# A change to a kernel

A Trainium2 kernel in raw Bass. Each change is traced through the code before it is run; then its result is given, and at the end why.

## The inputs

From the reference program:

~~~python
kernel_name = 'mk_gnn_preln_d1_gnn_r32_a978c8'
~~~

The reference program's inputs, by name, type and shape:

~~~text
x: float32 [3125, 64]
src: int32 [100000]
dst: int32 [100000]
edge_attr_64: float32 [100000, 64]
L0_gnn_enc_node_w: float32 [64, 64]
L0_gnn_enc_node_b: float32 [64]
L0_gnn_enc_edge_w: float32 [64, 64]
L0_gnn_enc_edge_b: float32 [64]
L0_gnn_ln_g: float32 [4, 64]
L0_gnn_ln_b: float32 [4, 64]
L0_gnn_mlp1_w: float32 [4, 64, 128]
L0_gnn_mlp1_b: float32 [4, 128]
L0_gnn_mlp_ln_g: float32 [4, 128]
L0_gnn_mlp_ln_b: float32 [4, 128]
L0_gnn_mlp2_w: float32 [4, 128, 64]
L0_gnn_mlp2_b: float32 [4, 64]
L0_gnn_t: float32 [4]
~~~

## The kernel

This version passes the check below. Parts that the changes do not touch are left out, as marked.

~~~python
import concourse.bass as bass
from concourse import mybir
from contextlib import ExitStack
F32 = mybir.dt.float32
BF16 = mybir.dt.bfloat16
I32 = mybir.dt.int32
U32 = mybir.dt.uint32
ALU = mybir.AluOpType
ACT = mybir.ActivationFunctionType
AX = mybir.AxisListType
N, H, E, L = 3125, 64, 100000, 4
H2 = 2 * H
# ... lines 13 to 15 left out
P = 128
SUB = 4
CH = P * SUB
NCH = 98
HALF = NCH * CH
HALF_AT = E - HALF
# ... lines 22 to 25 left out
NP, NK = 125, 25
# ... lines 27 to 32 left out
ECOLS = E // NP
HB = 10
NHB = ECOLS // HB
assert NHB % 2 == 0 and NHB * HB == ECOLS and NHB <= NCH - 4
SB = 500
NSB = E // SB
# ... lines 39 to 44 stand in the diff
        ctx.enter_context(nc.allow_non_contiguous_dma(reason="columns of parameters"))
        def sb(name, shape, dt=F32):
            return ctx.enter_context(nc.sbuf_tensor(name, shape, dt))
        def pb(name, shape, dt=F32):
            return ctx.enter_context(nc.psum_tensor(name, shape, dt))
        def sem(name):
            return ctx.enter_context(nc.semaphore(name))
# ... lines 52 to 64 stand in the diff
        t_all = sb("t_all", [P, L])
        enc_wb = sb("enc_wb", [H + 1, H])
        w1b = sb("w1b", [H + 1, L, H2])
        w2_all = sb("w2_all", [H2, L, H])
# ... lines 69 to 71 left out
        zero_row = sb("zero_row", [1, 2 * H])
        lng_all = sb("lng_all", [NP, L, H])
        lnb_all = sb("lnb_all", [NP, L, H])
        t_now = sb("t_now", [P, 1])
        w1_now = sb("w1_now", [H + 1, H2])
        w2_now = sb("w2_now", [H2, H])
        g1_now = sb("g1_now", [H2, 1])
# ... lines 79 to 95 stand in the diff
        rex = sb("rex", [P, CH])
        M = two("M", [P, CH + 1])
        S = two("S", [P, CH])
        W = two("W", [P, CH])
        sw_out = two("sw_out", [P, 2, SUB, 2, H])
# ... lines 101 to 123 left out
        fall_sb = sb("fall_sb", [NCH, 2, CH], BF16)
# ... lines 125 to 127 left out
        hi_b = sb("hi_b", [NP, ECOLS], BF16)
        lo_b = sb("lo_b", [NP, ECOLS], BF16)
        count_i = sb("count_i", [NP, NP], I32)
        count_b = sb("count_b", [NP, NP], BF16)
        hot_hi = two("hot_hi", [NP, HB, NP], BF16)
        hot_lo = two("hot_lo", [NP, HB, NK], BF16)
        hist = sb("hist", [NP, NK])
        hist_sum = sb("hist_sum", [NP, 1])
# ... lines 136 to 138 left out
        seam_col = sb("seam_col", [NP, 1])
        seam_row = sb("seam_row", [1, 4])
        seam_dst = sb("seam_dst", [H, 2], I32)
        drops = sb("drops", [NCH, 2, CH])
        drop_col = sb("drop_col", [NCH, 1])
        drop_flag = sb("drop_flag", [1, 1])
        unsorted_i = sb("unsorted_i", [1, 1], I32)
# ... lines 146 to 156 stand in the diff
        row_count = sb("row_count", [NP, 1])
        rank_row = sb("rank_row", [1, SB], I32)
        rank_cols = sb("rank_cols", [NP, ECOLS], I32)
        src_cols = sb("src_cols", [NP, ECOLS], I32)
# ... lines 161 to 164 left out
        zeros_b = sb("zeros_b", [NP, NP], BF16)
# ... lines 166 to 169 left out
        pA = pb("pA", [P, CH])
        pH = pb("pH", [P, CH])
        pX = [pb(f"pX{s}", [P, CH]) for s in range(2)]
        pR = [pb(f"pR{s}", [P, CH]) for s in range(2)]
        pT = [pb(f"pT{s}", [P, CH]) for s in range(2)]
        par_in = sem("par_in")
        dst_in = sem("dst_in")
# ... lines 177 to 183 stand in the diff
        block_in, block_seen, rank_summed, rank_mm, rank_ready, rank_stored, rank_base, rank_base_mm = (
            sem(n) for n in ("block_in", "block_seen", "rank_summed", "rank_mm", "rank_ready", "rank_stored", "rank_base", "rank_base_mm"))
        cols_in, move_in, move_ready, moved, move_free, resorted_in = (
            sem(n) for n in ("cols_in", "move_in", "move_ready", "moved", "move_free", "resorted_in"))
# ... lines 188 to 200 stand in the diff
        m_done = sem("m_done")
        d_done = sem("d_done")
        du_done = sem("du_done")
        ex_done = sem("ex_done")
        rex_done = sem("rex_done")
        sw_done = sem("sw_done")
        back_tp = sem("back_tp")
        back_sb = sem("back_sb")
# ... lines 209 to 223 left out
        sp_passed, pool_passed, pe_passed = (sem(f"{n}_passed") for n in ("sp", "pool", "pe"))
        N_PAR = 2 + 9 + 4 + 2
        def done(turn):
            return turn + (1 + PRE)
        def value(engine, v):
            return v if isinstance(v, int) else engine.snap(v)
        def edge_rows(ap, h, first):
            return ap[bass.ds(first, CH), :].rearrange("(p t) c -> p t c", t=SUB)
        block = ctx.enter_context(nc.Block())
        @block.sync
        def _(sp):
            sp.dma_start(x_in[:, :, :], x.rearrange("(p k) c -> p k c", k=NK)).then_inc(x_loaded, 16)
            def load_windows(table, signal):
                for h in range(2):
                    first = h * HALF_AT
                    sp.dma_start(dst_win[:, h, 1:], table[first:first + HALF].rearrange("(q j) -> q j", j=CH)).then_inc(signal, 16)
# ... lines 240 to 246 stand in the diff
            with sp.If(unsorted != 0):
                sp.sem_inc(rank_stored, 16)
# ... lines 249 to 260 left out
                sp.dma_start(src_cols[:, :], src.rearrange("(p c) -> p c", c=ECOLS)).then_inc(cols_in, 16)
                with sp.Fori(0, ECOLS) as c:
                    sp.wait_ge(move_free, c + 1)
# ... lines 264 to 331 stand in the diff
                q = value(sp, l * (NCH // 2))
                for s in range(2):
                    sp.wait_ge(sw_stored[s], q * 32 + 32 * (NCH // 2 + 1))
                    sp.wait_ge(m_stored[s], q * 16 + 16 * (NCH // 2 + 1))
                sp.sem_inc(sp_passed, 1)
                sp.dma_start(seam_m[:, 1:2], max_cols[:, bass.ds(seam_at, 1)]).then_inc(seam_in, 16)
                seam_row_ap = sw_rows[bass.ds(seam_at + HALF, 1), :].rearrange("o (s c) -> c (o s)", s=2)
                sp.dma_start(seam_sw1[:, :], seam_row_ap).then_inc(seam_in, 16)
                sp.wait_ge(seam_done, l + 1)
                sp.dma_start(sw_rows[bass.ds(seam_at + HALF, 1), :].rearrange("o (s c) -> c (o s)", s=2),
                             seam_sw[:, :]).then_inc(seam_stored, 16)
# ... lines 343 to 371 stand in the diff
            unsorted = pool.value_load(unsorted_i[0:1, 0:1], min_val=0, max_val=1)
            with pool.If(unsorted != 0):
                pool.sem_inc(move_free, 1)
                with pool.Fori(0, ECOLS) as c:
                    pool.wait_ge(move_in, c * 16 + 16)
                    pool.wait_ge(move_ready, c + 1)
                    pool.sem_inc(pool_passed, 1)
                    for table, rows in ((attr_sorted, move_attr), (src_sorted, move_src), (dst_sorted, move_dst)):
                        pool.indirect_dma_start(table, bass.IndirectOffsetOnAxis(move_rank[:, :].bitcast(U32), 0),
# ... lines 381 to 400 stand in the diff
                    for k in range(k0, k0 + w):
# ... lines 402 to 408 stand in the diff
        def _(act):
            for h in range(2):
                rows = slice(h * H, h * H + H)
                act.dma_start(edge_b2[rows, :], edge_b[:, None]).then_inc(par_in, 16)
            act.dma_start(t_all[:, :], t[None, :].to_broadcast([P, L])).then_inc(par_in, 16)
# ... lines 414 to 436 left out
            act.sem_inc(r_done, PRE)
            act.sem_inc(u_done, PRE)
            act.sem_inc(ex_done, PRE)
            act.sem_inc(back_sb, 2 * PRE)
            act.sem_inc(node_t_sb, PRE)
# ... lines 442 to 485 stand in the diff
                def to_sb(j):
                    act.wait_ge(node_tp, done(G0 + j))
                    act.wait_ge(y_mm, done(G0 + (j - 2)))
                    w = GROUPS[j][1]
                    act.activation(node_t[j % 2][0:H, 0:w * NP], (pA, pH)[j % 2][0:H, 0:w * NP], ACT.Copy).then_inc(node_t_sb, 1)
# ... lines 491 to 519 left out
                for j in range(NG + 1):
# ... lines 521 to 524 left out
                    if j + 2 < NG:
# ... lines 526 to 532 stand in the diff
        def _(pe):
            pe.wait_ge(consts, 8)
# ... lines 535 to 555 left out
            with pe.If(unsorted != 0):
                pe.wait_ge(rank_base, 1)
                pe.matmul(pH[0:NP, 0:1], below[:, :], row_count[:, :], start=True, stop=True).then_inc(rank_base_mm, 1)
                with pe.Fori(0, NSB) as b:
                    pe.wait_ge(rank_summed, b + 1)
                    pe.matmul(pT[0][0:1, 0:SB], ones_col[:, :], rank_part[:, :], start=True, stop=True).then_inc(rank_mm, 1)
            pe.sem_inc(attr_tp, PRE)
            pe.sem_inc(x_mm, PRE)
            pe.sem_inc(back_tp, 2 * PRE)
            pe.sem_inc(node_tp, PRE)
# ... lines 566 to 631 stand in the diff
                    pe.wait_ge(agg_done, done(G0 + j))
                    pe.wait_ge(node_t_sb, done(G0 + (j - 2)))
                    pe.sem_inc(pe_passed, 1)
                    for k in range(w):
                        last = pe.transpose((pA, pH)[j % 2][0:H, k * NP:(k + 1) * NP], agg[j % 2][:, k, :], ident[0:NP, 0:NP])
# ... lines 637 to 677 left out
        def _(dve):
# ... lines 679 to 709 left out
            for j, (k0, w) in enumerate(GROUPS):
                dve.wait_ge(enc_mm, j + 1)
                last = v.tensor_copy(z[:, k0:k0 + w, :], pX[j % 2][0:NP, 0:w * H].rearrange("p (k c) -> p k c", c=H))
                last.then_inc(enc_out, 1)
                if j == 0:
                    dve.wait_ge(order_tp, 1)
                    v.tensor_reduce(drop_flag[:, :], pT[0][0:1, 0:NCH], AX.X, ALU.max)
                    dve.drain()
# ... lines 718 to 724 stand in the diff
                v.memset(S[s][:, :], 0.0)
                v.memset(W[s][:, :], 0.0)
            dve.wait_ge(order_known, 1)
            unsorted = dve.value_load(unsorted_i[0:1, 0:1], min_val=0, max_val=1)
            with dve.If(unsorted != 0):
# ... lines 730 to 754 left out
                with dve.Fori(0, NSB) as b:
# ... lines 756 to 772 left out
                    v.tensor_copy(rank_row[:, :], pT[0][0:1, 0:SB]).then_inc(rank_ready, 1)
                dve.wait_ge(cols_in, 48)
                with dve.Fori(0, ECOLS) as c:
                    dve.wait_ge(move_free, c + 1)
# ... lines 777 to 788 stand in the diff
            v.tensor_scalar(seam_fall[:, :], seam_fall[:, :], FAR, None, ALU.mult)
# ... lines 790 to 810 left out
            def layer(l, first_layer=False):
# ... lines 812 to 817 left out
                v.tensor_copy(lng_now[:, :], lng_all[:, one, :].rearrange("p o n -> p (o n)"))
# ... lines 819 to 865 stand in the diff
                    v.tensor_reduce(hist_sum[:, :], hist[:, :], AX.X, ALU.add).then_inc(cum_step, 1)
                    v.memset(scr[:, :], 0.0)
# ... lines 868 to 873 stand in the diff
                    dve.drain()
                    v.tensor_scalar(scr[:, :], cum[:, :], float(HALF_AT), 1e9, ALU.is_le, ALU.mult)
# ... lines 876 to 887 left out
                    v.tensor_tensor(scr[:, :], scr[:, :], has_edges[:, :], ALU.mult)
                    dve.drain()
# ... lines 890 to 908 stand in the diff
                v.tensor_tensor(seam_m[:, 0:1], M[last_s][0:H, CUT_COL + 1:CUT_COL + 2], seam_fall[:, :], ALU.add)
# ... lines 910 to 999 left out
~~~

## The check

Each version is built for the chip and then run in the instruction-level simulator with its race detector on. The run must end, and the outputs must be finite and agree with the reference within bounds. A version can fail by a data race, a semaphore race, a deadlock, NaN or inf, wrong values, a read of memory that it has not written, or a refusal by the build. The simulator fills memory that was never written with NaN and refuses most reads of bytes that still belong to an earlier tile. The race detector takes semaphore waits and drains, with what follows from them, as order. Queue order serves between TensorE's matmuls and transposes, except in the row-tile case below; on another engine it does not order a compute instruction's write after an earlier compute instruction's read, whatever the distance. It also counts as data races, when nothing orders them, two engines on one PSUM bank and 32-partition quadrant, reads included; two matmuls from different row tiles of one tiling mode into one bank and quadrant; and two Pool instructions in which different Q7 cores both read or both write the same 16 partitions, the cores being counted from each operand's start partition. A wait on an engine's compute instruction covers its earlier compute instructions. Most reads of SBUF or PSUM bytes last written under another tensor's name are refused, padding included.

## Change 1, to the kernel above

~~~diff
--- before.py
+++ after.py
@@ -39,6 +39,12 @@
 assert NSB * SB == E
 EMPTY_ROW = 2 * HALF
 PRE = 2
+RING = 7
+USES = NCH // RING
+assert USES * RING == NCH
+AHEAD = RING - 1
+HOT_AT = 2
+assert HOT_AT + NHB + 4 < NCH
 def program(nc, x, src, dst, attr, enc_w, enc_b, edge_w, edge_b, ln_g, ln_b, w1, b1, g1, bb1, w2, b2, t, out):
     ctx = ExitStack()
     with ctx:
@@ -52,13 +58,13 @@
         z_rows = nc.dram_tensor("z_rows", (N, H), F32, kind="Internal").ap()
         sw_rows = nc.dram_tensor("sw_rows", (2 * HALF + 1, 2 * H), F32, kind="Internal").ap()
         max_cols = nc.dram_tensor("max_cols", (H, HALF), F32, kind="Internal").ap()
-        fall_rows = nc.dram_tensor("fall_rows", (2, HALF), BF16, kind="Internal").ap()
+        e_cols = nc.dram_tensor("e_cols", (NCH, P, CH), F32, kind="Internal").ap()
         rank_of = nc.dram_tensor("rank_of", (E,), I32, kind="Internal").ap()
         src_sorted = nc.dram_tensor("src_sorted", (E, 1), I32, kind="Internal").ap()
         dst_sorted = nc.dram_tensor("dst_sorted", (E, 1), I32, kind="Internal").ap()
         attr_sorted = nc.dram_tensor("attr_sorted", (E, H), F32, kind="Internal").ap()
         ident = sb("ident", [P, P])
-        half_sel = sb("half_sel", [2, P], BF16)
+        chunk_sel = sb("chunk_sel", [NCH, NCH], BF16)
         below = sb("below", [NP, NP])
         edge_w2 = sb("edge_w2", [P, P])
         edge_b2 = sb("edge_b2", [P, 1])
@@ -79,17 +85,18 @@
         bb1_now = sb("bb1_now", [H2, 1])
         lng_now = sb("lng_now", [NP, H])
         lnb_now = sb("lnb_now", [NP, H])
-        idx_in = [sb(f"idx_in{s}", [P, 2, SUB], I32) for s in range(2)]
+        src_win = sb("src_win", [NCH, 2, CH], I32)
+        idx_all = sb("idx_all", [P, 2, SUB, NCH], I32)
         row_idx = sb("row_idx", [NP, NK], I32)
         has_edges = sb("has_edges", [NP, NK])
         seam_end = sb("seam_end", [1, 1], I32)
         seam_fall = sb("seam_fall", [H, 1])
         def two(name, shape, dt=F32):
             return [sb(f"{name}{s}", shape, dt) for s in range(2)]
-        attr_in = two("attr_in", [P, SUB, 2, H])
-        fall_in = two("fall_in", [2, CH], BF16)
-        zsrc = two("zsrc", [P, SUB, 2, H])
-        attr_t = two("attr_t", [P, CH])
+        attr_in = two("attr_in", [P, 2, SUB, H])
+        attr_t = sb("attr_t", [P, CH])
+        e_in = [sb(f"e_in{b}", [P, CH]) for b in range(RING)]
+        zsrc = [sb(f"zsrc{b}", [P, SUB, 2, H]) for b in range(RING)]
         r = two("r", [P, CH])
         du = two("du", [P, 2, CH])
         ex = two("ex", [P, 2, CH])
@@ -146,11 +153,11 @@
         node_i = sb("node_i", [NP, NK], I32)
         node_f = sb("node_f", [NP, NK])
         dst_all = sb("dst_all", [NP, SB], I32)
-        dst_all_f = sb("dst_all_f", [NP, SB])
-        is_node = sb("is_node", [NP, SB])
-        nth = sb("nth", [NP, SB])
-        rank_part = sb("rank_part", [NP, SB])
-        no_add = sb("no_add", [NP, SB])
+        dst_all_f = e_in[0][0:NP, 0:SB]
+        is_node = e_in[1][0:NP, 0:SB]
+        nth = e_in[2][0:NP, 0:SB]
+        rank_part = e_in[3][0:NP, 0:SB]
+        no_add = e_in[4][0:NP, 0:SB]
         ones_col = sb("ones_col", [NP, 1])
         block_count = sb("block_count", [NP, NK])
         next_rank = sb("next_rank", [NP, NK])
@@ -177,7 +184,8 @@
         x_loaded = sem("x_loaded")
         consts = sem("consts")
         dve_consts = sem("dve_consts")
-        fall_ready, fall_stored = sem("fall_ready"), sem("fall_stored")
+        fall_ready, zero_stored = sem("fall_ready"), sem("zero_stored")
+        src_in, src_f_ready, idx_tp, idx_ready = (sem(n) for n in ("src_in", "src_f_ready", "idx_tp", "idx_ready"))
         hot_ready, hot_used, hist_done, cum_step, cum_mm = (sem(n) for n in ("hot_ready", "hot_used", "hist_done", "cum_step", "cum_mm"))
         seam_known = sem("seam_known")
         order_step, order_tp, order_known = sem("order_step"), sem("order_tp"), sem("order_known")
@@ -188,13 +196,16 @@
         enc_in, enc_tp, enc_sb, enc_mm, enc_out = (sem(n) for n in ("enc_in", "enc_tp", "enc_sb", "enc_mm", "enc_out"))
         z_ready, z_stored = sem("z_ready"), sem("z_stored")
         layer_par = sem("layer_par")
-        idx_loaded = [sem(f"idx_loaded{s}") for s in range(2)]
-        loads = [sem(f"loads{s}") for s in range(2)]
-        gathered = [sem(f"gathered{s}") for s in range(2)]
+        attr_loaded = [sem(f"attr_loaded{s}") for s in range(2)]
+        e_loaded = [sem(f"e_loaded{b}") for b in range(RING)]
+        e_stored = [sem(f"e_stored{b}") for b in range(RING)]
+        gathered = [sem(f"gathered{b}") for b in range(RING)]
         m_stored = [sem(f"m_stored{s}") for s in range(2)]
         sw_stored = [sem(f"sw_stored{s}") for s in range(2)]
         attr_tp = sem("attr_tp")
         attr_sb = sem("attr_sb")
+        e_mm = sem("e_mm")
+        e_ready = sem("e_ready")
         x_mm = sem("x_mm")
         r_done = sem("r_done")
         u_done = sem("u_done")
@@ -240,7 +251,11 @@
                     tail = table[first:first + HALF - CH].rearrange("(q j) -> q j", j=CH)
                     sp.dma_start(dst_win[1:NCH, h, 0:1], tail[:, CH - 1:CH]).then_inc(signal, 16)
                 sp.dma_start(seam_dst[:, :], table[HALF_AT - 1:HALF_AT + 1][None, :].to_broadcast([H, 2])).then_inc(signal, 16)
+            def load_src(table, signal):
+                for h in range(2):
+                    sp.dma_start(src_win[:, h, :], table[h * HALF_AT:h * HALF_AT + HALF].rearrange("(q j) -> q j", j=CH)).then_inc(signal, 16)
             load_windows(dst, dst_in)
+            load_src(src, src_in)
             sp.dma_start(dst_cols[:, :], dst.rearrange("(p c) -> p c", c=ECOLS)).then_inc(cols_in, 16)
             sp.wait_ge(order_known, 1)
             unsorted = sp.value_load(unsorted_i[0:1, 0:1], min_val=0, max_val=1)
@@ -264,68 +279,61 @@
                     sp.sem_inc(sp_passed, 1)
                     sp.dma_start(move_attr[:, :], attr.rearrange("(p c) h -> p c h", c=ECOLS)[:, bass.ds(c, 1), :].rearrange("p o h -> p (o h)")).then_inc(move_in, 16)
                 sp.wait_ge(move_free, ECOLS + 1)
+                sp.wait_ge(src_in, 32)
                 load_windows(dst_sorted.rearrange("e o -> (e o)"), resorted_in)
-            def load(first_edge, s):
-                with sp.If(unsorted != 0):
-                    for h in range(2):
-                        sp.dma_start(attr_in[s][:, :, h, :], edge_rows(attr_sorted, h, first_edge + h * HALF_AT)).then_inc(loads[s], 16)
-                with sp.Else():
-                    for h in range(2):
-                        sp.dma_start(attr_in[s][:, :, h, :], edge_rows(attr, h, first_edge + h * HALF_AT)).then_inc(loads[s], 16)
-                sp.dma_start(fall_in[s][:, :], fall_rows[:, bass.ds(first_edge, CH)]).then_inc(loads[s], 16)
-            def load_idx(first_edge, s):
-                def load_from(table):
-                    for h in range(2):
-                        sp.dma_start(idx_in[s][:, h, :], table[bass.ds(first_edge + h * HALF_AT, CH)].rearrange("(p t) -> p t", t=SUB)).then_inc(idx_loaded[s], 16)
-                with sp.If(unsorted != 0):
-                    load_from(src_sorted.rearrange("e o -> (e o)"))
-                with sp.Else():
-                    load_from(src)
-            def store_m(first_edge, s, g):
-                sp.wait_ge(m_done, done(g))
-                sp.sem_inc(sp_passed, 1)
-                sp.dma_start(max_cols[:, bass.ds(first_edge, CH)], M[s][H:P, 1:CH + 1]).then_inc(m_stored[s], 16)
-            def store_sw(first_edge, s, g):
-                sp.wait_ge(back_sb, 2 * g + 2 * (1 + PRE))
-                for h in range(2):
-                    sp.dma_start(edge_rows(sw_rows, h, first_edge + h * HALF).rearrange("p t c -> p (t c)"),
-                                 sw_out[s][:, h, :, :, :].rearrange("p t s c -> p (t s c)")).then_inc(sw_stored[s], 16)
+                load_src(src_sorted.rearrange("e o -> (e o)"), resorted_in)
             for s in range(2):
                 sp.sem_inc(m_stored[s], 16)
                 sp.sem_inc(sw_stored[s], 32)
-                load_idx(s * CH, s)
+            def load_attr(table, c):
+                for h in range(2):
+                    sp.dma_start(attr_in[c % 2][:, h, :, :], edge_rows(table, h, h * HALF_AT + c * CH)).then_inc(attr_loaded[c % 2], 16)
+            def load_e(c):
+                sp.dma_start(e_in[c % RING][:, :], e_cols[c, :, :]).then_inc(e_loaded[c % RING], 16)
+            def store_m(g0, c):
+                sp.wait_ge(m_done, done(g0 + c))
+                sp.dma_start(max_cols[:, c * CH:(c + 1) * CH], M[c % 2][H:P, 1:CH + 1]).then_inc(m_stored[c % 2], 16)
+            def store_sw(g0, c):
+                sp.wait_ge(back_sb, 2 * g0 + 2 * (c + 1 + PRE))
+                for h in range(2):
+                    sp.dma_start(edge_rows(sw_rows, h, c * CH + h * HALF).rearrange("p t c -> p (t c)"),
+                                 sw_out[c % 2][:, h, :, :, :].rearrange("p t s c -> p (t s c)")).then_inc(sw_stored[c % 2], 16)
+            def first_layer(table):
+                for c in range(2):
+                    load_attr(table, c)
+                for c in range(NCH):
+                    if c + 2 < NCH:
+                        sp.wait_ge(attr_tp, done(c))
+                        load_attr(table, c + 2)
+                    sp.wait_ge(e_ready, c + 1)
+                    sp.dma_start(e_cols[c, :, :], e_in[c % RING][:, :]).then_inc(e_stored[c % RING], 16)
+                    if c >= 1:
+                        store_m(0, c - 1)
+                    if c >= 2:
+                        store_sw(0, c - 2)
+                for c in range(AHEAD):
+                    sp.wait_ge(e_stored[c], 16 * USES)
+                    sp.wait_ge(x_mm, done(NCH - RING + c))
+                    load_e(c)
             sp.wait_ge(z_ready, 1)
             sp.dma_start(z_rows.rearrange("(p k) c -> p k c", k=NK), z[:, :, :]).then_inc(z_stored, 16)
-            sp.wait_ge(fall_ready, 1)
-            for h in range(2):
-                sp.dma_start(fall_rows[h, :].rearrange("(q j) -> q j", j=CH), fall_sb[:, h, :]).then_inc(fall_stored, 16)
-            sp.dma_start(sw_rows[EMPTY_ROW:EMPTY_ROW + 1, :], zero_row[:, :]).then_inc(fall_stored, 16)
-            sp.wait_ge(fall_stored, 48)
-            for s in range(2):
-                load(s * CH, s)
-            def layer(l, seam_at):
-                def step(first, g, q, s, load_at=None, sw=True):
-                    at = first + 2 * CH if load_at is None else load_at
-                    sp.wait_ge(gathered[s], q * 128 + 128)
-                    sp.sem_inc(sp_passed, 1)
-                    load_idx(at, s)
-                    sp.wait_ge(attr_tp, done(g))
-                    sp.sem_inc(sp_passed, 1)
-                    load(at, s)
-                    store_m(first, s, g)
-                    if sw:
-                        store_sw(first - 3 * CH, 1 - s, g - 3)
-                g0, q0 = value(sp, l * NCH), value(sp, l * (NCH // 2))
-                for c in range(4):
-                    step(c * CH, g0 + c, q0 + c // 2, c % 2, sw=c >= 3)
-                with sp.Fori(2, NCH // 2 - 1) as i:
-                    first, g, q = sp.snap(i * (2 * CH)), sp.snap(g0 + i * 2), sp.snap(q0 + i)
-                    for s in range(2):
-                        step(first + s * CH, g + s, q, s)
+            sp.dma_start(sw_rows[EMPTY_ROW:EMPTY_ROW + 1, :], zero_row[:, :]).then_inc(zero_stored, 16)
+            with sp.If(unsorted != 0):
+                first_layer(attr_sorted)
+            with sp.Else():
+                first_layer(attr)
+            def next_layer(g0):
+                for c in range(NCH):
+                    sp.wait_ge(x_mm, done(g0 + (c - 1)))
+                    load_e((c + AHEAD) % NCH)
+                    if c >= 1:
+                        store_m(g0, c - 1)
+                    if c >= 2:
+                        store_sw(g0, c - 2)
+            def end_layer(l, g0, seam_at):
+                store_m(g0, NCH - 1)
                 for c in range(NCH - 2, NCH):
-                    step(c * CH, g0 + c, q0 + c // 2, c % 2, load_at=(c % 2) * CH)
-                for c in range(NCH - 3, NCH):
-                    store_sw(c * CH, c % 2, g0 + c)
+                    store_sw(g0, c)
                 if seam_at is None:
                     sp.wait_ge(seam_known, 1)
                     seam_at = sp.value_load(seam_end[0:1, 0:1], min_val=0, max_val=HALF - 1)
@@ -343,29 +351,29 @@
                 sp.wait_ge(z_ready, l + 2)
                 sp.dma_start(z_rows.rearrange("(p k) c -> p k c", k=NK), z[:, :, :]).then_inc(z_stored, 16)
                 return seam_at
-            seam_at = layer(0, None)
+            seam_at = end_layer(0, 0, None)
             with sp.Fori(1, L) as l:
-                layer(l, seam_at)
+                g0 = value(sp, l * NCH)
+                next_layer(g0)
+                end_layer(l, g0, seam_at)
             sp.wait_ge(z_stored, 16 * (L + 1))
             sp.wait_ge(out_ready, 1)
             sp.dma_start(out.rearrange("(p k) c -> p k c", k=NK), x_in[:, :, :]).then_inc(out_stored, 16)
-            for s in range(2):
-                sp.wait_ge(loads[s], 48 * (L * NCH // 2 + 1))
-                sp.wait_ge(idx_loaded[s], 32 * (L * NCH // 2 + 1))
+            for b in range(RING):
+                sp.wait_ge(e_loaded[b], 16 * ((L - 1) * USES + (1 if b < AHEAD else 0)))
             sp.wait_ge(out_stored, 16)
         @block.gpsimd
         def _(pool):
             pool.memset(ident[:, :], 0.0).then_inc(consts, 1)
             pool.memset(below[:, :], 0.0).then_inc(consts, 1)
-            pool.memset(half_sel[:, :], 0.0).then_inc(consts, 1)
+            pool.memset(chunk_sel[:, :], 0.0).then_inc(consts, 1)
             pool.wait_ge(consts, 3)
             pool.affine_select(out=ident[:, :], in_=ident[:, :], compare_op=ALU.not_equal, fill=1.0, base=0,
                                pattern=[[-1, P]], channel_multiplier=1).then_inc(consts, 1)
             pool.affine_select(out=below[:, :], in_=below[:, :], compare_op=ALU.is_ge, fill=1.0, base=0,
                                pattern=[[-1, NP]], channel_multiplier=1).then_inc(consts, 1)
-            pool.affine_select(out=half_sel[:, :].rearrange("p (m c) -> p m c", c=H),
-                               in_=half_sel[:, :].rearrange("p (m c) -> p m c", c=H), compare_op=ALU.not_equal,
-                               fill=1.0, base=0, pattern=[[-1, 2], [0, H]], channel_multiplier=1).then_inc(consts, 1)
+            pool.affine_select(out=chunk_sel[:, :], in_=chunk_sel[:, :], compare_op=ALU.not_equal, fill=1.0, base=0,
+                               pattern=[[-1, NCH]], channel_multiplier=1).then_inc(consts, 1)
             pool.iota(node_i[:, :], pattern=[[1, NK]], base=0, channel_multiplier=NK).then_inc(consts, 1)
             pool.iota(count_i[:, :], pattern=[[1, NP]], base=0, channel_multiplier=0).then_inc(consts, 1)
             pool.wait_ge(order_known, 1)
@@ -381,20 +389,20 @@
                                                 rows[:, :], None).then_inc(moved, 16)
                     pool.wait_ge(moved, c * 48 + 48)
                     pool.sem_inc(move_free, 1)
-            def layer(l):
+            pool.wait_ge(idx_ready, 2)
+            def layer(l, first_layer=False):
                 pool.wait_ge(z_stored, l * 16 + 16)
                 pool.sem_inc(pool_passed, 1)
-                with pool.Fori(0, NCH // 2) as i:
-                    g, q = pool.snap(l * NCH + i * 2), pool.snap(l * (NCH // 2) + i)
-                    for s in range(2):
-                        pool.wait_ge(x_mm, done(g + (s - 2)))
-                        pool.wait_ge(idx_loaded[s], q * 32 + 32)
+                g0 = value(pool, l * NCH)
+                for c in range(NCH):
+                    if c >= RING or not first_layer:
+                        pool.wait_ge(x_mm, done(g0 + (c - RING)))
                         pool.sem_inc(pool_passed, 1)
-                        for h in range(2):
-                            for t4 in range(SUB):
-                                pool.indirect_dma_start(
-                                    zsrc[s][:, t4, h, :], None, z_rows,
-                                    bass.IndirectOffsetOnAxis(idx_in[s][:, h, t4:t4 + 1].bitcast(U32), 0)).then_inc(gathered[s], 16)
+                    for h in range(2):
+                        for t4 in range(SUB):
+                            pool.indirect_dma_start(
+                                zsrc[c % RING][:, t4, h, :], None, z_rows,
+                                bass.IndirectOffsetOnAxis(idx_all[:, h, t4, c:c + 1].bitcast(U32), 0)).then_inc(gathered[c % RING], 16)
                 pool.wait_ge(seam_stored, l * 16 + 16)
                 pool.sem_inc(pool_passed, 1)
                 for j, (k0, w) in enumerate(GROUPS):
@@ -402,7 +410,7 @@
                         pool.indirect_dma_start(
                             node_sw[:, k, :, :].rearrange("p s c -> p (s c)"), None, sw_rows,
                             bass.IndirectOffsetOnAxis(row_idx[:, k:k + 1].bitcast(U32), 0)).then_inc(node_in[j], 16)
-            layer(0)
+            layer(0, first_layer=True)
             with pool.Fori(1, L) as l:
                 layer(l)
         @block.scalar
@@ -442,44 +450,46 @@
             act.sem_inc(sd1_done, PRE)
             act.sem_inc(hid_done, PRE)
             act.sem_inc(sd2_done, PRE)
-            def layer(l):
+            def layer(l, first_layer=False):
                 act.wait_ge(layer_par, l + 1)
-                def messages(s, g):
-                    act.wait_ge(attr_tp, done(g))
-                    act.activation(attr_t[s][:, :], pA[:, :], ACT.Copy).then_inc(attr_sb, 1)
-                    act.wait_ge(x_mm, done(g))
-                    act.wait_ge(rex_done, done(g - 2))
-                    act.activation(r[s][:, :], pX[s][:, :], ACT.Relu, bias=edge_b2[:, :]).then_inc(r_done, 1)
-                    act.wait_ge(r_done, done(g))
+                g0, q0 = value(act, l * NCH), value(act, l * (NCH // 2))
+                def attr_to_sb(c):
+                    act.wait_ge(attr_tp, done(c))
+                    act.activation(attr_t[:, :], pA[:, :], ACT.Copy).then_inc(attr_sb, 1)
+                def edge_embedding(c):
+                    act.wait_ge(e_mm, c + 1)
+                    if c >= RING:
+                        act.wait_ge(e_stored[c % RING], 16 * (c // RING))
+                    act.activation(e_in[c % RING][:, :], pA[:, :], ACT.Identity, bias=edge_b2[:, :]).then_inc(e_ready, 1)
+                def messages(c):
+                    s = c % 2
+                    act.wait_ge(x_mm, done(g0 + c))
+                    act.wait_ge(rex_done, done(g0 + (c - 2)))
+                    act.activation(r[s][:, :], pX[s][:, :], ACT.Relu).then_inc(r_done, 1)
+                    act.wait_ge(r_done, done(g0 + c))
                     act.activation(du[s][:, 1, :], r[s][:, :], ACT.Copy, scale=t_now[:, 0:1]).then_inc(u_done, 1)
-                def exps(s, g):
-                    act.wait_ge(du_done, done(g))
-                    act.activation(ex[s][:, :, :], du[s][:, :, :], ACT.Exp).then_inc(ex_done, 1)
-                def copy_out(s, g, q):
-                    act.wait_ge(sw_stored[s], q * 32 + 32)
+                def exps(c):
+                    act.wait_ge(du_done, done(g0 + c))
+                    act.activation(ex[c % 2][:, :, :], du[c % 2][:, :, :], ACT.Exp).then_inc(ex_done, 1)
+                def copy_out(c):
+                    act.wait_ge(sw_stored[c % 2], q0 * 32 + (c // 2 + 1) * 32)
                     for b in range(2):
-                        act.wait_ge(back_tp, 2 * g + (2 * PRE + b + 1))
-                        act.activation(sw_out[s][:, :, 2 * b:2 * b + 2, :, :].rearrange("p h t s c -> p (t s) h c"),
+                        act.wait_ge(back_tp, 2 * g0 + 2 * c + (2 * PRE + b + 1))
+                        act.activation(sw_out[c % 2][:, :, 2 * b:2 * b + 2, :, :].rearrange("p h t s c -> p (t s) h c"),
                                        pT[b][:, :].rearrange("p (a h c) -> p a h c", a=4, h=2), ACT.Copy).then_inc(back_sb, 1)
-                def step(c, g, q, a=True, e=True, o=True):
-                    if a:
-                        messages((c + 1) % 2, g + (c + 1))
-                    if o:
-                        copy_out(c % 2, g + (c - 2), q + (c - 2) // 2)
-                    if e:
-                        exps(c % 2, g + c)
-                g0, q0 = value(act, l * NCH), value(act, l * (NCH // 2))
-                step(-1, g0, q0, e=False, o=False)
-                for c in range(2):
-                    step(c, g0, q0, o=False)
-                with act.Fori(1, NCH // 2 - 1) as i:
-                    g, q = act.snap(g0 + i * 2), act.snap(q0 + i)
-                    for c in range(2):
-                        step(c, g, q)
-                step(NCH - 2, g0, q0)
-                step(NCH - 1, g0, q0, a=False)
-                step(NCH, g0, q0, a=False, e=False)
-                step(NCH + 1, g0, q0, a=False, e=False)
+                if first_layer:
+                    attr_to_sb(0)
+                    edge_embedding(0)
+                for c in range(NCH):
+                    messages(c)
+                    if first_layer and c + 1 < NCH:
+                        attr_to_sb(c + 1)
+                    if c >= 1:
+                        copy_out(c - 1)
+                    if first_layer and c + 1 < NCH:
+                        edge_embedding(c + 1)
+                    exps(c)
+                copy_out(NCH - 1)
                 act.wait_ge(seam_max, l + 1)
                 act.activation(seam_e[:, :], seam_m[:, :], ACT.Exp).then_inc(seam_exp, 1)
                 G0 = value(act, l * NG)
@@ -526,7 +536,7 @@
                         to_sb(j + 2)
                     if j >= 1:
                         deviation2(j - 1)
-            layer(0)
+            layer(0, first_layer=True)
             with act.Fori(1, L) as l:
                 layer(l)
         @block.tensor
@@ -566,66 +576,90 @@
             pe.sem_inc(y_mm, PRE)
             pe.sem_inc(hat_tp, PRE)
             pe.sem_inc(o_mm, PRE)
+            pe.wait_ge(src_f_ready, 1)
+            for h in range(2):
+                for t4 in range(SUB):
+                    last = pe.transpose(pR[h][:, t4 * NCH:(t4 + 1) * NCH], drops[:, h, t4:CH:SUB], ident[0:NCH, 0:NCH])
+                last.then_inc(idx_tp, 1)
             def layer(l, first_layer=False):
+                g0 = value(pe, l * NCH)
                 pe.wait_ge(z_ready, l + 1)
-                def front(s, g, q):
-                    pe.wait_ge(loads[s], q * 48 + 48)
-                    pe.wait_ge(d_done, done(g - 2))
-                    pe.matmul(pR[s][:, :], half_sel[:, :], fall_in[s][:, :], start=True, stop=True)
+                if first_layer:
+                    pe.wait_ge(fall_ready, 1)
+                    pe.wait_ge(idx_ready, 2)
+                def attr_to_channels(c):
+                    pe.wait_ge(attr_loaded[c % 2], 32 * (c // 2 + 1))
+                    if c >= 1:
+                        pe.wait_ge(e_ready, c)
                     for t4 in range(SUB):
-                        last = pe.transpose(pA[:, t4:CH:SUB], attr_in[s][:, t4, :, :].rearrange("p h c -> p (h c)"), ident[:, :])
+                        last = pe.transpose(pA[:, t4:CH:SUB], attr_in[c % 2][:, :, t4, :], ident[:, :])
                     last.then_inc(attr_tp, 1)
-                    pe.wait_ge(attr_sb, done(g))
-                    pe.matmul(pX[s][:, :], edge_w2[:, :], attr_t[s][:, :], start=True, stop=False, skip_group_check=True)
-                    pe.wait_ge(gathered[s], q * 128 + 128)
+                def edge_linear(c):
+                    pe.wait_ge(attr_sb, done(c))
+                    pe.matmul(pA[:, :], edge_w2[:, :], attr_t[:, :], start=True, stop=True).then_inc(e_mm, 1)
+                def falls(c):
+                    pe.wait_ge(d_done, done(g0 + (c - 2)))
+                    for h in range(2):
+                        pe.matmul(pR[c % 2][h * H:(h + 1) * H, :], chunk_sel[:, c:c + 1].to_broadcast([NCH, H]), fall_sb[:, h, :],
+                                  start=True, stop=True)
+                def add_edges(c):
+                    if first_layer:
+                        pe.wait_ge(e_ready, c + 1)
+                    else:
+                        pe.wait_ge(e_loaded[c % RING], value(pe, (l - 1) * (16 * USES)) + 16 * (c // RING + 1))
+                    pe.wait_ge(r_done, done(g0 + (c - 2)))
+                    pe.matmul(pX[c % 2][:, :], ident[:, :], e_in[c % RING][:, :], start=True, stop=False, skip_group_check=True)
+                def add_nodes(c):
+                    pe.wait_ge(gathered[c % RING], value(pe, l * (128 * USES)) + 128 * (c // RING + 1))
                     for t4 in range(SUB):
-                        last = pe.matmul(pX[s][:, t4:CH:SUB], zsrc[s][:, t4, :, :].rearrange("p h c -> p (h c)"), ident[:, :],
+                        last = pe.matmul(pX[c % 2][:, t4:CH:SUB], zsrc[c % RING][:, t4, :, :].rearrange("p h c -> p (h c)"), ident[:, :],
                                          start=False, stop=(t4 == SUB - 1), skip_group_check=True)
                     last.then_inc(x_mm, 1)
-                def back(s, g):
-                    pe.wait_ge(sw_done, done(g))
+                def back(c):
+                    pe.wait_ge(sw_done, done(g0 + c))
                     for b in range(2):
-                        pe.wait_ge(back_sb, 2 * g + (2 * PRE + b - 1))
+                        pe.wait_ge(back_sb, 2 * g0 + 2 * c + (2 * PRE + b - 1))
                         for t4 in range(2 * b, 2 * b + 2):
                             for n, scanned in enumerate((S, W)):
                                 at = ((t4 % 2) * 2 + n) * P
-                                last = pe.transpose(pT[b][:, at:at + P], scanned[s][:, t4:CH:SUB], ident[:, :])
+                                last = pe.transpose(pT[b][:, at:at + P], scanned[c % 2][:, t4:CH:SUB], ident[:, :])
                         last.then_inc(back_tp, 1)
-                def step(c, g, q, a=True, o=True):
-                    if a:
-                        front((c + 1) % 2, g + (c + 1), q + (c + 1) // 2)
-                    if o:
-                        back(c % 2, g + (c - 2))
-                g0, q0 = value(pe, l * NCH), value(pe, l * (NCH // 2))
-                for c in range(-1, 2):
-                    step(c, g0, q0, o=False)
-                i0 = 1
+                hist_mm = dict(skip_group_check=True)
+                def count_nodes(n):
+                    pe.wait_ge(hot_ready, n + 1)
+                    for col in range(HB):
+                        last = pe.matmul(pH[0:NP, 0:NK], hot_hi[n % 2][:, col, :], hot_lo[n % 2][:, col, :],
+                                         start=False, stop=False, **hist_mm)
+                    last.then_inc(hot_used, 1)
                 if first_layer:
-                    hist_mm = dict(skip_group_check=True)
+                    attr_to_channels(0)
+                    edge_linear(0)
                     pe.matmul(pH[0:NP, 0:NK], zeros_b[:, :], zeros_b[:, 0:NK], start=True, stop=False, **hist_mm)
-                    i0 += NHB // 2
-                    with pe.Fori(1, i0) as i:
-                        g, q = pe.snap(g0 + i * 2), pe.snap(q0 + i)
-                        for c in range(2):
-                            step(c, g, q)
-                            pe.wait_ge(hot_ready, i * 2 + (c - 1))
-                            for col in range(HB):
-                                last = pe.matmul(pH[0:NP, 0:NK], hot_hi[c][:, col, :], hot_lo[c][:, col, :],
-                                                 start=False, stop=False, **hist_mm)
-                            last.then_inc(hot_used, 1)
-                    pe.matmul(pH[0:NP, 0:NK], zeros_b[:, :], zeros_b[:, 0:NK], start=False, stop=True,
-                              **hist_mm).then_inc(hist_done, 1)
-                    pe.wait_ge(cum_step, 1)
-                    pe.matmul(pH[0:NP, 64:65], below[:, :], hist_sum[:, :], start=True, stop=True).then_inc(cum_mm, 1)
-                    pe.wait_ge(cum_step, 2)
-                    pe.transpose(pH[0:1, 128:128 + NP], seam_col[:, :], ident[0:NP, 0:NP]).then_inc(cum_mm, 1)
-                with pe.Fori(i0, NCH // 2 - 1) as i:
-                    g, q = pe.snap(g0 + i * 2), pe.snap(q0 + i)
-                    for c in range(2):
-                        step(c, g, q)
-                step(NCH - 2, g0, q0)
-                for c in range(NCH - 1, NCH + 2):
-                    step(c, g0, q0, a=False)
+                falls(0)
+                add_edges(0)
+                for c in range(NCH):
+                    add_nodes(c)
+                    if first_layer and c + 1 < NCH:
+                        attr_to_channels(c + 1)
+                    if c >= 1:
+                        back(c - 1)
+                    if first_layer and c + 1 < NCH:
+                        edge_linear(c + 1)
+                    if first_layer and 0 <= c - 1 - HOT_AT < NHB:
+                        count_nodes(c - 1 - HOT_AT)
+                    if first_layer and c - 1 - HOT_AT == NHB:
+                        pe.matmul(pH[0:NP, 0:NK], zeros_b[:, :], zeros_b[:, 0:NK], start=False, stop=True,
+                                  **hist_mm).then_inc(hist_done, 1)
+                    if first_layer and c - 1 - HOT_AT == NHB + 1:
+                        pe.wait_ge(cum_step, 1)
+                        pe.matmul(pH[0:NP, 64:65], below[:, :], hist_sum[:, :], start=True, stop=True).then_inc(cum_mm, 1)
+                    if first_layer and c - 1 - HOT_AT == NHB + 2:
+                        pe.wait_ge(cum_step, 2)
+                        pe.transpose(pH[0:1, 128:128 + NP], seam_col[:, :], ident[0:NP, 0:NP]).then_inc(cum_mm, 1)
+                    if c + 1 < NCH:
+                        falls(c + 1)
+                        add_edges(c + 1)
+                back(NCH - 1)
                 G0 = value(pe, l * NG)
                 def to_channels(j):
                     k0, w = GROUPS[j]
@@ -718,7 +752,6 @@
                     v.tensor_copy(unsorted_i[:, :], drop_flag[:, :]).then_inc(order_known, 1)
             dve.wait_ge(enc_out, NG)
             dve.sem_inc(z_ready, 1)
-            dve.sem_inc(hot_used, PRE)
             v.memset(hres[:, :, :], 0.0)
             for s in range(2):
                 v.memset(M[s][:, :], 0.0)
@@ -777,12 +810,17 @@
                     for to, table in ((move_rank, rank_cols), (move_src, src_cols), (move_dst, dst_cols)):
                         v.tensor_copy(to[:, :], table[:, bass.ds(c, 1)])
                     dve.drain().then_inc(move_ready, 1)
-                dve.wait_ge(resorted_in, 16 * 5)
+                dve.wait_ge(resorted_in, 16 * 7)
             with dve.Else():
                 dve.wait_ge(cols_in, 16)
+            dve.wait_ge(src_in, 32)
+            v.tensor_copy(drops[:, :, :], src_win[:, :, :]).then_inc(src_f_ready, 1)
             for h in range(2):
                 v.tensor_tensor(dst_d[:, h, :], dst_win[:, h, 1:], dst_win[:, h, 0:CH], ALU.not_equal)
             dve.drain()
+            for h in range(2):
+                dve.wait_ge(idx_tp, h + 1)
+                v.tensor_copy(idx_all[:, h, :, :], pR[h][:, 0:SUB * NCH].rearrange("p (t q) -> p t q", q=NCH)).then_inc(idx_ready, 1)
             v.tensor_scalar(fall_sb[:, :, :], dst_d[:, :, :], FAR, None, ALU.mult).then_inc(fall_ready, 1)
             v.tensor_tensor(seam_fall[:, :], seam_dst[:, 0:1], seam_dst[:, 1:2], ALU.not_equal)
             dve.drain()
@@ -819,47 +857,36 @@
                 v.tensor_copy(lnb_now[:, :], lnb_all[:, one, :].rearrange("p o n -> p (o n)"))
                 dve.drain().then_inc(layer_par, 1)
                 v.tensor_tensor(hres[:, :, :], hres[:, :, :], b2_all[:, one, :].to_broadcast([NP, NK, H]), ALU.add)
-                def step(c, g, q, b=True, d=True):
+                g0, q0 = value(dve, l * NCH), value(dve, l * (NCH // 2))
+                def running_max(c):
                     s, s1 = c % 2, (c - 1) % 2
-                    g_b, g_d = g + c, g + (c - 1)
-                    if b:
-                        dve.wait_ge(u_done, done(g_b))
-                        dve.wait_ge(m_stored[s], (q + c // 2) * 16 + 16)
-                        v.tensor_tensor_scan(M[s][:, 1:CH + 1], pR[s][:, :], du[s][:, 1, :], M[s1][:, CH:CH + 1], ALU.add, ALU.max)
-                        v.tensor_copy(M[s][:, 0:1], M[s1][:, CH:CH + 1]).then_inc(m_done, 1)
-                    if d:
-                        dve.wait_ge(ex_done, done(g_d))
-                        dve.wait_ge(sw_done, done(g_d - 1))
-                        v.tensor_tensor(rex[:, :], r[s1][:, :], ex[s1][:, 1, :], ALU.mult).then_inc(rex_done, 1)
-                    if b:
-                        dve.wait_ge(m_done, done(g_b))
-                        v.tensor_tensor(du[s][:, 0, :], pR[s][:, :], M[s][:, 0:CH], ALU.add).then_inc(d_done, 1)
-                    if d:
-                        dve.wait_ge(back_tp, 2 * g_d + (2 * PRE - 2))
-                        v.tensor_tensor_scan(S[s1][:, :], ex[s1][:, 0, :], ex[s1][:, 1, :], S[s][:, CH - 1:CH], ALU.mult, ALU.add)
-                    if b:
-                        dve.wait_ge(d_done, done(g_b))
-                        v.tensor_tensor(du[s][:, :, :], du[s][:, :, :], M[s][:, None, 1:CH + 1].to_broadcast([P, 2, CH]),
-                                        ALU.subtract).then_inc(du_done, 1)
-                    if d:
-                        dve.wait_ge(rex_done, done(g_d))
-                        v.tensor_tensor_scan(W[s1][:, :], ex[s1][:, 0, :], rex[:, :], W[s][:, CH - 1:CH], ALU.mult, ALU.add).then_inc(sw_done, 1)
-                g0, q0 = value(dve, l * NCH), value(dve, l * (NCH // 2))
-                step(0, g0, q0, d=False)
-                step(1, g0, q0)
-                i0 = 1
-                if first_layer:
-                    i0 += NHB // 2
-                    with dve.Fori(1, i0) as i:
-                        g, q = dve.snap(g0 + i * 2), dve.snap(q0 + i)
-                        for c in range(2):
-                            step(c, g, q)
-                            dve.wait_ge(hot_used, done(i * 2 + (c - 4)))
-                            cols = bass.ds(i * (2 * HB) + (c - 2) * HB, HB)
-                            v.tensor_tensor(hot_hi[c][:, :, :], count_b[:, None, 0:NP].to_broadcast([NP, HB, NP]),
-                                            hi_b[:, cols][:, :, None].to_broadcast([NP, HB, NP]), ALU.is_equal)
-                            v.tensor_tensor(hot_lo[c][:, :, :], count_b[:, None, 0:NK].to_broadcast([NP, HB, NK]),
-                                            lo_b[:, cols][:, :, None].to_broadcast([NP, HB, NK]), ALU.is_equal).then_inc(hot_ready, 1)
+                    dve.wait_ge(u_done, done(g0 + c))
+                    dve.wait_ge(m_stored[s], q0 * 16 + (c // 2 + 1) * 16)
+                    v.tensor_tensor_scan(M[s][:, 1:CH + 1], pR[s][:, :], du[s][:, 1, :], M[s1][:, CH:CH + 1], ALU.add, ALU.max)
+                    v.tensor_copy(M[s][:, 0:1], M[s1][:, CH:CH + 1]).then_inc(m_done, 1)
+                    dve.wait_ge(m_done, done(g0 + c))
+                    v.tensor_tensor(du[s][:, 0, :], pR[s][:, :], M[s][:, 0:CH], ALU.add).then_inc(d_done, 1)
+                    dve.wait_ge(d_done, done(g0 + c))
+                    v.tensor_tensor(du[s][:, :, :], du[s][:, :, :], M[s][:, None, 1:CH + 1].to_broadcast([P, 2, CH]),
+                                    ALU.subtract).then_inc(du_done, 1)
+                def running_sums(c):
+                    s, s1 = c % 2, (c - 1) % 2
+                    dve.wait_ge(ex_done, done(g0 + c))
+                    dve.wait_ge(sw_done, done(g0 + (c - 1)))
+                    v.tensor_tensor(rex[:, :], r[s][:, :], ex[s][:, 1, :], ALU.mult).then_inc(rex_done, 1)
+                    dve.wait_ge(back_tp, 2 * g0 + 2 * c + (2 * PRE - 2))
+                    v.tensor_tensor_scan(S[s][:, :], ex[s][:, 0, :], ex[s][:, 1, :], S[s1][:, CH - 1:CH], ALU.mult, ALU.add)
+                    dve.wait_ge(rex_done, done(g0 + c))
+                    v.tensor_tensor_scan(W[s][:, :], ex[s][:, 0, :], rex[:, :], W[s1][:, CH - 1:CH], ALU.mult, ALU.add).then_inc(sw_done, 1)
+                def node_one_hots(n):
+                    if n >= 2:
+                        dve.wait_ge(hot_used, n - 1)
+                    cols = slice(n * HB, (n + 1) * HB)
+                    v.tensor_tensor(hot_hi[n % 2][:, :, :], count_b[:, None, 0:NP].to_broadcast([NP, HB, NP]),
+                                    hi_b[:, cols][:, :, None].to_broadcast([NP, HB, NP]), ALU.is_equal)
+                    v.tensor_tensor(hot_lo[n % 2][:, :, :], count_b[:, None, 0:NK].to_broadcast([NP, HB, NK]),
+                                    lo_b[:, cols][:, :, None].to_broadcast([NP, HB, NK]), ALU.is_equal).then_inc(hot_ready, 1)
+                def node_ends_1():
                     dve.wait_ge(hist_done, 1)
                     v.tensor_copy(hist[:, :], pH[0:NP, 0:NK])
                     dve.drain()
@@ -868,6 +895,7 @@
                     dve.drain()
                     v.tensor_tensor_scan(cum[:, :], hist[:, :], scr[:, :], 0.0, ALU.add, ALU.add)
                     v.tensor_scalar(has_edges[:, :], hist[:, :], 0.0, None, ALU.is_gt)
+                def node_ends_2():
                     dve.wait_ge(cum_mm, 1)
                     dve.drain()
                     v.tensor_scalar(cum[:, :], cum[:, :], pH[0:NP, 64:65], None, ALU.add)
@@ -890,19 +918,24 @@
                     v.tensor_scalar(scr[:, :], scr[:, :], float(EMPTY_ROW), None, ALU.add)
                     dve.drain()
                     v.tensor_copy(row_idx[:, :], scr[:, :])
+                def node_ends_3():
                     dve.wait_ge(cum_mm, 2)
                     v.tensor_reduce(seam_row[:, 0:1], pH[0:1, 128:128 + NP], AX.X, ALU.min)
                     dve.drain()
                     v.tensor_scalar(seam_row[:, 1:2], seam_row[:, 0:1], -float(1 + HALF_AT), None, ALU.add)
                     dve.drain()
                     v.tensor_copy(seam_end[:, :], seam_row[:, 1:2]).then_inc(seam_known, 1)
-                with dve.Fori(i0, NCH // 2 - 1) as i:
-                    g, q = dve.snap(g0 + i * 2), dve.snap(q0 + i)
-                    for c in range(2):
-                        step(c, g, q)
-                step(NCH - 2, g0, q0)
-                step(NCH - 1, g0, q0)
-                step(NCH, g0, q0, b=False)
+                for c in range(NCH):
+                    running_max(c)
+                    running_sums(c)
+                    if first_layer and 0 <= c - HOT_AT < NHB:
+                        node_one_hots(c - HOT_AT)
+                    if first_layer and c - HOT_AT == NHB + 1:
+                        node_ends_1()
+                    if first_layer and c - HOT_AT == NHB + 2:
+                        node_ends_2()
+                    if first_layer and c - HOT_AT == NHB + 3:
+                        node_ends_3()
                 last_s = (NCH - 1) % 2
                 dve.wait_ge(sw_done, g0 + (NCH + PRE))
                 dve.wait_ge(seam_in, l * 32 + 32)
~~~

### Trace

1. The diff, in order.
- Constants: RING=7, USES=14, AHEAD=6, HOT_AT=2.
- DRAM: `fall_rows` becomes `e_cols`. `half_sel` becomes `chunk_sel` [98,98].
- SBUF: `src_win`, `idx_all`, seven `e_in`, seven `zsrc`, one `attr_t`; five rank scratch names become views of `e_in[0..4]`.
- Semaphores: `zero_stored`, `src_in`, `src_f_ready`, `idx_tp`, `idx_ready`, `attr_loaded`, `e_loaded`, `e_stored`, `gathered` (7), `e_mm`, `e_ready`.
- SP: src windows; a first layer that stores `e_cols`; later layers that reload them.
- Pool: selector and gathers into seven slots. ACT: edge embedding into `e_in`. PE: index transposes in pR, falls by `chunk_sel`, edges by `ident`. DVE: index copy, scans unpipelined, histogram spread over chunks.

2. Index path. `src_win[q,h,j]` is src at h*49824+512q+j. `drops[:, h, t4:CH:SUB]` is [98,128]; its transpose fills 98 columns at t4*98, 392 fp32 in all, inside one bank. Position j=4p+t4 matches `edge_rows`, so `idx_all[p,h,t4,c]` is right. DVE reads pR[h] after `idx_tp` h+1 while PE writes only the other bank. PE's first `falls` follows `idx_ready` 2, and so do the gathers. Resort count: five window loads plus two src loads is 7, matching `16 * 7`; the reload of `src_win` follows `src_in` 32. Is the earlier read of `drops` ordered before its rewrite? The printed wait `order_tp` sits between; the producing lines are left out, but the reduction result passes through PE.

3. Rank views. They carry the name `e_in`, so no foreign name arises. DVE's use precedes `fall_ready`, PE's matmuls on `rank_part` precede its own `edge_linear(0)`, and ACT writes `e_in[0]` after `e_mm` 1. Ordered.

4. Falls. Column c of `chunk_sel` broadcast to 64 columns selects row c of `fall_sb`. The outputs at partitions 0 and 64 cover quadrants 0–1 and 2–3, so the second start flag leaves the first half's bits alone, by the per-quadrant zero region that the Trainium skill's PSUM page states. Both use row position 0. Overwriting pR[c%2] waits `d_done` of c-2, the later of DVE's two reads. Closed.

5. pA and attr_t in the first layer. `attr_to_channels(c)` waits `e_ready` c, after ACT's read of chunk c-1. `edge_linear(c)` waits `attr_sb`. ACT rewrites `attr_t` for c+1 after `attr_tp` c+1, which PE issues after `edge_linear(c)`. `attr_in` reloads wait `attr_tp` of c. All ordered.

6. Deadlock, first trips. PE at c=0: nodes 0, attr 1, linear 1, falls 1, edges 1. ACT at c=0: messages 0, attr 1, embedding 1, exps 0. DVE runs max 0, then sums 0 after exps 0. PE `back(0)` comes at c=1, then ACT `copy_out(0)`. At c=3 `copy_out(2)` needs `sw_stored[0]` 64; SP stores chunk 0 at its c=2 after `e_ready` 3, which ACT gave at c=1. `e_ready` 8 needs `e_stored[0]` 16, from SP's c=0. No cycle.
Histogram: DVE makes batch n at c=n+2, PE uses it at c=n+3; batch 79 at 81 and 82. PE closes at 83, DVE reads at 83; `cum_step` 1 meets PE at 84, `cum_step` 2 at 85. No cycle.

7. DVE and ACT hazards. `rex` waits `sw_done` c-1; S[s] waits `back_tp` 2c+2, counting the four pre-increments, which is `back(c-2)` complete. `du` and `r` are rewritten after `rex_done` c-2. `ex` is rewritten after `du_done` c, which covers the scans of c-1. Closed.

8. Gathers. Slot c%7 waits `x_mm` of chunk c-7. 98 is 14*7, so slots line up across layers. Each use adds 8*16=128; PE waits l*1792+128*(c//7+1). Only one use is in flight per slot. Closed.

9. Reload counts. First layer ends by loading 0..5. Layer 1 at c=0 loads chunk 6 into slot 6; at c=1 chunk 7 into slot 0; at c=92 chunk 0 again. Slot 0 then stands at 16+13*16+16=240, which layer 2 wants as 224+16. Final totals are 43 loads for slots 0..5 and 42 for slot 6, as the last waits say.

10. Does each reload follow the store that reads the same slot? The store is `sp.dma_start(e_cols[c, :, :], e_in[c % RING][:, :]).then_inc(e_stored[c % RING], 16)`. The end of the first layer waits `e_stored[c], 16 * USES` only for c in 0..5. Chunk 97 uses slot 97%7=6 and is that slot's 14th store, value 224. ACT's largest wait on slot 6 is at c=97: 16*(97//7)=208, which covers the stores up to chunk 90. No printed wait asks for 224 on `e_stored[6]`, and the name is new, so unchanged lines hold none.
Layer 1 at c=0 waits only `x_mm` of chunk 97, then `load_e(6)` writes `e_in[6]`. That wait orders PE's read but not the store's read. At c=91 of layer 1, `load_e(97)` also reads `e_cols[97]`, whose write was never waited for.

11. Can the shared SP queue or later waits supply the order? `end_layer` waits `sw_stored` and `m_stored`, which belong to other transfers. The Trainium skill's page on DMA says that two DMAs through the same engine or queue are not ordered in their writes, and that the ordering available is the completion semaphore. A later transfer's completion is not FIFO evidence either. So the pair stays unordered on both branches of `unsorted`.

12. A second omission of that kind: `sp.dma_start(sw_rows[EMPTY_ROW:EMPTY_ROW + 1, :], zero_row[:, :]).then_inc(zero_stored, 16)`. The removed code waited `fall_stored, 48`; nothing waits `zero_stored`. Pool's `node_sw` gathers read `sw_rows`, and `row_idx` adds `EMPTY_ROW` for some nodes. Whether the detector counts the whole table or only the rows touched is not printed, so this is possible rather than certain.

13. Space and registers. The rings add about 24 KB, against roughly 14 KB removed by aliases and dropped buffers, plus 7 KB of index tables; the total cannot be formed. Many `value(pe, ...)` snaps appear in the unrolled body; the register limit is not stated.

14. Weighing. Arithmetic, slots, banks and progress close. What stays open is store 97 from `e_in[6]` against `load_e(6)`, met at the first chunk of layer 1 on every schedule, with the unwaited zero row beside it. In time the store would have finished long before, so values would be right; the detector goes by semaphores. Forecast: a data race on `e_in[6]` or `e_cols`, or on `sw_rows`.

Verdict before the run: it fails with a data race (chance of passing: 19 in 100).

### Result

The version was refused by the build.

~~~text
AssertionError: matmul: the stationary operand (lhsT) lowers to [[512, 128], [256, 2], [1, 64]], which must be a [K, M] pattern with exactly one free dimension (got 3 dims including the partition dim); slice or rearrange lhsT so its free dims merge (the compiler back end: "RHS AP can only have one free dimension")
  line 542, in program: @block.tensor
  line 708, in _: layer(0, first_layer=True)
  line 635, in layer: attr_to_channels(0)
  line 595, in attr_to_channels: last = pe.transpose(pA[:, t4:CH:SUB], attr_in[c % 2][:, :, t4, :], ident[:, :])
~~~

## Trying a fix

The message refuses `attr_in[c % 2][:, :, t4, :]` as `lhsT` of the transpose: `[[512, 128], [256, 2], [1, 64]]` has two free dimensions. Change 1 declared `attr_in` as `[P, 2, SUB, H]`, so at fixed `t4` the two halves lie SUB * H = 256 elements apart while a row is 64 long, and no rearrange merges them. A repair can put the halves side by side for each `t4`, as `zsrc` has them: `[P, SUB, 2, H]` gives one run of 128. Declaration, load and transpose must agree. The other printed stationary operands have one free dimension. The build stops before the open points of steps 10 and 12: no wait asks for 224 on `e_stored[6]`, so `e_cols[97]` can be read unordered, and none reads `zero_stored`. Both missing waits are added on SP.

~~~diff
--- before.py
+++ after.py
@@ -94,5 +94,5 @@
         def two(name, shape, dt=F32):
             return [sb(f"{name}{s}", shape, dt) for s in range(2)]
-        attr_in = two("attr_in", [P, 2, SUB, H])
+        attr_in = two("attr_in", [P, SUB, 2, H])
         attr_t = sb("attr_t", [P, CH])
         e_in = [sb(f"e_in{b}", [P, CH]) for b in range(RING)]
@@ -288,5 +288,5 @@
             def load_attr(table, c):
                 for h in range(2):
-                    sp.dma_start(attr_in[c % 2][:, h, :, :], edge_rows(table, h, h * HALF_AT + c * CH)).then_inc(attr_loaded[c % 2], 16)
+                    sp.dma_start(attr_in[c % 2][:, :, h, :], edge_rows(table, h, h * HALF_AT + c * CH)).then_inc(attr_loaded[c % 2], 16)
             def load_e(c):
                 sp.dma_start(e_in[c % RING][:, :], e_cols[c, :, :]).then_inc(e_loaded[c % RING], 16)
@@ -312,4 +312,5 @@
                     if c >= 2:
                         store_sw(0, c - 2)
+                sp.wait_ge(e_stored[RING - 1], 16 * USES)
                 for c in range(AHEAD):
                     sp.wait_ge(e_stored[c], 16 * USES)
@@ -319,4 +320,5 @@
             sp.dma_start(z_rows.rearrange("(p k) c -> p k c", k=NK), z[:, :, :]).then_inc(z_stored, 16)
             sp.dma_start(sw_rows[EMPTY_ROW:EMPTY_ROW + 1, :], zero_row[:, :]).then_inc(zero_stored, 16)
+            sp.wait_ge(zero_stored, 16)
             with sp.If(unsorted != 0):
                 first_layer(attr_sorted)
@@ -593,5 +595,5 @@
                         pe.wait_ge(e_ready, c)
                     for t4 in range(SUB):
-                        last = pe.transpose(pA[:, t4:CH:SUB], attr_in[c % 2][:, :, t4, :], ident[:, :])
+                        last = pe.transpose(pA[:, t4:CH:SUB], attr_in[c % 2][:, t4, :, :].rearrange("p h c -> p (h c)"), ident[:, :])
                     last.then_inc(attr_tp, 1)
                 def edge_linear(c):
~~~

The operand becomes `[[512, 128], [1, 128]]`, with channels in the same order as `zsrc`, and the tile keeps its size. Slot 6 gets 14 stores, so 224 is reached before the wait ends; the zero row's wait comes before any chunk, so neither can deadlock. The seam's `seam_stored` then carries both orders to Pool. Risks left: the many `value(pe, ...)` snaps of the unrolled loop, the step-0 broadcast of `chunk_sel` as `lhsT`, and left-out lines. Passing is somewhat more likely than not. Chance of passing: 64 in 100.

The patched version passed the check.

The run confirms that the new `attr_in` layout cures the refusal; the patched version was not run on a chip. The two added waits were not tested alone, so neither is proven needed. "so `e_cols[97]` can be read unordered" likely overstates: `end_layer` waits for later increments that cover store 97. The slot 6 wait thus likely adds order that is not needed, and holds loads 0 to 5 behind that store. The same increments likely cover the zero row's write too; the `zero_stored` wait could also stand on Pool before the `node_sw` gathers.

## Why change 1 failed

The deciding rule is the build's: the stationary operand must have exactly one free dimension. Before the change, `attr_in` was declared `[P, SUB, 2, H]` and its slice at `t4` passed through `rearrange("p h c -> p (h c)")`, so the halves lay 64 apart and merged.

On a chip. The build refuses this version, so no program exists and nothing reaches a chip.

The trace in hindsight. Step 5's statements about order hold, but it is where the fault was missed. It took up `attr_in` only for reload order and closed with "All ordered"; no step formed the access pattern of the transpose's operand. The removed `rearrange("p h c -> p (h c)")` was the hint.

Step 11's conclusion that the pair stays unordered likely does not hold either, and step 14 rested its forecast on it. The Trainium skill's page on DMA says that a semaphore increment lands only after every earlier write from that SDMA engine. The `e_cols` store (128 partitions) and the later `max_cols` stores (64) both divide by 16, so by that page's rule each likely uses all 16 engines. The `m_stored` waits in `end_layer` then cover store 97 before `load_e(6)` is issued. Step 10's remark that the write of `e_cols[97]` was never waited for holds only for a wait on its own semaphore. The patched version waits for slot 6 outright, so its run does not test this.

Step 12 is right that no printed wait reads `zero_stored`, but it looked only for a wait on that semaphore. The zero row is issued from SP before the `sw_rows` stores, which have 128 partitions and so likely use all 16 engines. Their increments then land after the zero row's write, and `end_layer` waits for them before it issues the transfer that raises `seam_stored`, for which Pool waits. So that pair is likely ordered too. A version without the `zero_stored` wait but with the new layout was not run.

To carry over. When a change reorders the dimensions of a tile that feeds TensorE as the stationary operand, write out step and count for each slice and check that the free dimensions merge into one. Before calling two DMAs unordered, check whether the waited increment of a DMA issued between them, on the same engines, already covers the earlier one's writes.
